# A change to a kernel

A Trainium2 kernel in raw Bass. Each change is traced through the code before it is run; then its result is given, and at the end why.

## The inputs

From the reference program:

~~~python
kernel_name = 'mk_conv_preact_d2_conv_nchw96_d9cb63'
~~~

The reference program's inputs, by name, type and shape:

~~~text
x: float32 [4, 96, 48, 48]
L0_conv_w1: float32 [192, 96]
L0_conv_b1: float32 [192]
L0_conv_w2: float32 [96, 192]
L0_conv_b2: float32 [96]
L0_conv_ln_w: float32 [96]
L0_conv_ln_b: float32 [96]
L1_conv_in_proj_w: float32 [384, 96]
L1_conv_conv_w: float32 [192, 1, 3, 3]
L1_conv_conv_b: float32 [192]
L1_conv_x_proj_w: float32 [4, 38, 192]
L1_conv_dt_proj_w: float32 [4, 192, 6]
L1_conv_dt_proj_b: float32 [4, 192]
L1_conv_A_log: float32 [4, 192, 16]
L1_conv_Ds: float32 [4, 192]
L1_conv_ln_g: float32 [192]
L1_conv_ln_b: float32 [192]
L1_conv_c1_w: float32 [384, 192, 1, 1]
L1_conv_c1_b: float32 [384]
L1_conv_bn1_g: float32 [384]
L1_conv_bn1_b: float32 [384]
L1_conv_bn1_m: float32 [384]
L1_conv_bn1_v: float32 [384]
L1_conv_c2_w: float32 [384, 1, 3, 3]
L1_conv_c2_b: float32 [384]
L1_conv_bn2_g: float32 [384]
L1_conv_bn2_b: float32 [384]
L1_conv_bn2_m: float32 [384]
L1_conv_bn2_v: float32 [384]
L1_conv_c3_w: float32 [96, 384, 1, 1]
L1_conv_c3_b: float32 [96]
L1_conv_se1_w: float32 [48, 96]
L1_conv_se1_b: float32 [48]
L1_conv_se2_w: float32 [96, 48]
L1_conv_se2_b: float32 [96]
~~~

## The kernel

This version passes the check below. Parts that the changes do not touch are left out, as marked.

~~~python
from contextlib import ExitStack
import concourse.bass as bass
from concourse import mybir
BATCH, C, H, W = 4, 96, 48, 48
L = H * W
E = 192
NSTATE = 16
RANK = 6
TOPK = 8
HALF_WIN = 6
ROWS = 8
CH = ROWS * W
NCH = L // CH
TQ_Y, TQ_X = 8, 16
KEY_Y, KEY_X = TQ_Y + 2 * HALF_WIN, TQ_X + 2 * HALF_WIN
KEYS = KEY_Y * KEY_X
KC = 4 * KEY_X
NKC = KEYS // KC
NT_Y, NT_X = H // TQ_Y, W // TQ_X
TILES = NT_Y * NT_X
PADW = W + 2
PADN = PADW * PADW
QS = 6
PC = L // 3
PC_CUTS = [(0, 512), (512, PC - 512)]
RUNS = 3 * QS
PIECES = RUNS * NSTATE
RING = 8
BLOCK = 4
Y_BANK, B_BANK, C_BANK = 0, 2, (4, 6)
DT_AT = 4
LN_1E12 = 27.631021115928547
CUB_SCALE = 3 ** -0.5
LOG_MARGIN = 6e-8
NEG = -1e30
XR = 2 * RANK
def key_origin(i, j):
    return (min(max(TQ_Y * i - HALF_WIN, 0), H - KEY_Y), min(max(TQ_X * j - HALF_WIN, 0), W - KEY_X))
def kind(i, n):
    return 0 if i == 0 else (2 if i == n - 1 else 1)
PACK = [("ident", 128), ("gmean", C), ("mean96", C), ("sum96", C), ("mean192", 128),
# ... lines 42 to 47 left out
BACK = [("c1a", 2 * E), ("c1bm", 2 * E), ("c3", 3 * C), ("se1", E // 4), ("se2", E // 2)]
def columns(table):
    at, out = 0, {}
    for name, width in table:
        out[name] = (at, width)
        at += width
    return out, at
PCOL, PWIDTH = columns(PACK)
BCOL, BWIDTH = columns(BACK)
XPM = 96 + XR
XPW = 3 * 4 * XPM
class Signal:
    def __init__(self, ctx, nc, name, per=1):
        self.sem = ctx.enter_context(nc.semaphore(name))
        self.per = per
    def at(self, b, k=None):
        return b * self.per + (self.per if k is None else k)
def build(nc, x, pack, back, xpw, masks, maskq, sels, out):
    f32, bf16 = mybir.dt.float32, mybir.dt.bfloat16
    ALU, ACT, AX = mybir.AluOpType, mybir.ActivationFunctionType, mybir.AxisListType
    with ExitStack() as ctx:
        def sb(name, shape, dt=f32):
            return ctx.enter_context(nc.sbuf_tensor(name, shape, dt))
        def sig(name, per=1):
            return Signal(ctx, nc, name, per)
        PK = sb("packed_weights", [128, PWIDTH])
        SEL = sb("state_selectors", [96, 3 * NSTATE * 128], bf16)
        MQ = sb("window_query_rows", [24, 128], bf16)
        X1 = sb("x_after_layer0", [C, L])
        XS = [sb(f"scan_input_{g}", [128, L]) for g in range(3)]
        PBC = sb("b_c_split_rows", [96, 4, L], bf16)
        RD = sb("dt_rows", [32 + XR, L])
        U = sb("work", [128, 5 * L + 2 * RING * PC + L])
        TW = sb("softplus_w", [128, L])
        TL = sb("softplus_l", [128, L])
        SM = sb("small", [128, 128])
        CARRY = sb("scan_state", [128, NSTATE])
        NA = sb("neg_a", [128, QS * NSTATE])
        PS = ctx.enter_context(nc.psum_tensor("psum", [128, 8, 512], f32))
        def w(name, rows=128, lo=0, n=None):
            at, width = PCOL[name]
            return PK[0:rows, at + lo:at + lo + (width - lo if n is None else n)]
        def wb(name, rows=128, lo=0, n=None):
            at, width = BCOL[name]
            return TW[0:rows, at + lo:at + lo + (width - lo if n is None else n)]
        def u(at, width=L, rows=128):
            return U[0:rows, at:at + width]
        def two_banks(bank):
            return PS[:, bank:bank + 2, :].rearrange("p a n -> p (a n)")[:, 0:PC]
        def piece_at(r):
            q, i = divmod(r, 3)
            return (2 - i if q % 2 else i) * PC
        def chunked(ap):
            return ap.rearrange("p (a b) -> p a b", b=CH)
        def image(ap):
            return ap.rearrange("p (h w) -> p h w", w=W)
        def image_t(ap):
            return ap.rearrange("p (w h) -> p h w", h=H)
        def ps6(rows, lo=0):
            return PS[lo:lo + rows, 0:NCH, 0:CH]
        def ps_rows(rows, lo=0):
            return ps6(rows, lo).rearrange("p a (r w) -> p a r w", w=W)
        def interior(pad):
            v = pad.rearrange("p (h w) -> p h w", w=PADW)[:, 1:1 + H, 1:1 + W]
            return v.rearrange("p (a r) w -> p a r w", r=ROWS)
        def one(name, rows=C, at=0):
            return w(name, rows, at, 1)
        def small(k, rows=C, n=1):
            return SM[0:rows, k:k + n]
        BN_STATS = 0
        MV, VC, DM, MG, STD, RSTD = 36, 38, 39, 40, 42, 44
# ... lines 119 to 121 left out
        CT = 104
        EPS5, ONE, CUBB, CUBC, LEAST = 120, 121, 122, 123, 124
        XG, XN, XL, SQ, NR, DD = (k * L for k in range(6))
        HID = [3 * L, 4 * L]
        at = 6 * L
# ... lines 127 to 131 left out
        assert at <= 11 * L
        def tb(name, t, rows=128):
            a, width = tile_at[name]
            return u(a + (t % 2) * width, width, rows)
        MK = PBC[0:24, 0:3, :].rearrange("p a n -> p (a n)")[:, 0:9 * KEYS]
        X0 = XS[0][0:C, :]
        FG = 0
        PAD = [L, L + PADN]
        FDIAG = L + 2 * PADN
        ACC = FDIAG + 9 * 128
        R1 = ACC + L
        T2 = R1 + L
        XP = T2 + L // 2
        assert XP + XPW <= 11 * L
        mid = u(T2, L // 2, 96).bitcast(bf16)
        G = [k * PC for k in range(RING)]
        A = [(RING + k) * PC for k in range(RING)]
        top = 2 * RING * PC
        DL = [top, top + L]
        CS = [top + 2 * L, top + 3 * L]
        UX = top + 4 * L
        YS = top + 5 * L
        YA, YB, SA, SBQ, SD = (k * L for k in range(5))
        PAD2 = [5 * L + k * PADN for k in range(3)]
        ZG = PAD2[2] + PADN
        BDIAG = ZG + L
        assert BDIAG + 9 * 128 <= 6 * L + 2 * RING * PC
        MIX = [4 * L, 3 * L, 2 * L]
        T3, OUT = 0, L
# ... lines 161 to 178 left out
                                        "agg_psum", "enhanced"))
        hid_psum, hid_ready, ffn_psum, x1_part, x1_ready = (sig(n, p) for n, p in (
            ("hidden_psum", 2), ("hidden", 2), ("ffn_psum", 1), ("x1_partial", 1), ("x1", 1)))
        pad_zero, fdiag, xi_psum, xi_pad, conv_psum, xs_ready = (sig(n, p) for n, p in (
            ("pads_zero", 1), ("conv_diag", 1), ("xi_psum", 2), ("xi_padded", 2), ("conv_psum", 1),
            ("scan_inputs", 4)))
        xp_psum, hi_ready, r1_ready, mid_ready, mid_moved, lo_ready, rd_ready = (sig(n, p) for n, p in (
            ("x_proj_psum", 4), ("split_hi", 4), ("split_rest", 4), ("split_mid", 4), ("split_mid_moved", 4),
            ("split_lo", 4), ("dt_rows_ready", 2)))
        dt_psum, dt_sb, sp_abs, sp_exp, sp_square, sp_ln, sp_quad, sp_cubic, sp_log1p, dlt_ready, cs_ready, \
            ux_ready = (sig(n, p) for n, p in (
                ("dt_psum", QS * 3), ("dt_raw", QS * 3), ("softplus_abs", QS), ("softplus_exp", QS),
                ("softplus_square", QS), ("softplus_ln", QS), ("softplus_quadratic", QS), ("softplus_cubic", QS),
                ("softplus_log1p", QS), ("dlt", QS), ("dlt_cumsum", QS), ("dlt_x", QS)))
        a_ready, g_ready, gu_ready, b_full, b_used, scanned, carried, c_full, ch_ready, y_added = (
# ... lines 194 to 210 left out
        LOADS = 3 * 16
        CONSTS = 2
        def alone(eng, *waits):
            for signal, count in waits:
                eng.wait_ge(signal.sem, count)
            eng.sem_inc(settled[eng.engine].sem, 1)
        block = ctx.enter_context(nc.Block())
        @block.sync
        def _(sp):
# ... lines 220 to 222 left out
            with sp.Fori(0, BATCH) as b:
                alone(sp, (batch_free, batch_free.at(b)))
                sp.dma_start(X0, x[bass.ds(b * C, C), :]).then_inc(x_in.sem, 16)
                sp.dma_start(MK, masks).then_inc(mask_in.sem, 16)
                sp.wait_ge(x1_ready.sem, x1_ready.at(b))
                sp.dma_start(u(XP, XPW), xpw).then_inc(xpw_in.sem, 16)
                sp.wait_ge(y_out.sem, y_out.at(b))
                sp.dma_start(TW[:, 0:BWIDTH], back).then_inc(back_in.sem, 16)
                alone(sp, (out_ready, out_ready.at(b)))
                sp.dma_start(out[bass.ds(b * C, C), :], u(OUT, L, C)).then_inc(stored.sem, 16)
# ... lines 233 to 236 left out
        def _(pool):
# ... lines 238 to 241 left out
            with pool.Fori(0, BATCH) as b:
                xn_img, xg_img = image(u(XN, L, C)), image(u(XG, L, C))
                def copies(t):
                    i, j = divmod(t, NT_X)
                    ky, kx = key_origin(i, j)
                    alone(pool, *([(kt_psum, kt_psum.at(b, t - 1))] if t >= 2 else []))
                    nc.gpsimd.tensor_copy(tb("query", t, C).rearrange("p (h w) -> p h w", w=TQ_X),
                                          xn_img[:, TQ_Y * i:TQ_Y * (i + 1), TQ_X * j:TQ_X * (j + 1)])\
                        .then_inc(q_ready.sem, 1)
                    nc.gpsimd.tensor_copy(tb("keys", t, C).rearrange("p (h w) -> p h w", w=KEY_X),
                                          xg_img[:, ky:ky + KEY_Y, kx:kx + KEY_X]).then_inc(k_ready.sem, 1)
                pool.wait_ge(xn_ready.sem, xn_ready.at(b))
                copies(0)
                for t in range(TILES):
                    if t + 1 < TILES:
                        copies(t + 1)
                    pool.wait_ge(exp2_ready.sem, exp2_ready.at(b, t + 1))
                    nc.gpsimd.tensor_tensor(tb("wts", t), tb("exp", t), tb("wts", t), ALU.subtract)\
                        .then_inc(wts_ready.sem, 1)
                alone(pool, (x1_ready, x1_ready.at(b)))
                nc.gpsimd.memset(u(PAD[0], 2 * PADN), 0.0).then_inc(pad_zero.sem, 1)
                for k in range(4):
                    alone(pool, (mid_ready, mid_ready.at(b, k + 1)))
                    nc.gpsimd.tensor_copy(PBC[32:64, k, :], mid[32:64, :]).then_inc(mid_moved.sem, 1)
                def cubic(q):
                    pool.wait_ge(sp_quad.sem, sp_quad.at(b, q + 1))
                    nc.gpsimd.tensor_tensor(TW[:, :], TW[:, :], u(CS[q % 2]), ALU.mult).then_inc(sp_cubic.sem, 1)
                def save_state(r, n):
                    q, i = divmod(r, 3)
                    t = b * PIECES + r * NSTATE + n
                    k = n % RING
                    alone(pool, (scanned, t + 1))
                    last = G[k] + (0 if q % 2 else PC - 1)
                    nc.gpsimd.tensor_copy(CARRY[:, n:n + 1], U[:, last:last + 1]).then_inc(carried.sem, 1)
                cubic(0)
                pending = []
                for r in range(RUNS):
                    q, i = divmod(r, 3)
                    if i == 0:
                        pool.wait_ge(dlt_ready.sem, dlt_ready.at(b, q + 1))
                        if q >= 1:
                            pool.wait_ge(gu_ready.sem, gu_ready.at(b, r * NSTATE))
                        nc.gpsimd.tensor_tensor(u(UX), u(DL[q % 2]), XS[q // 2][:, :], ALU.mult)\
                            .then_inc(ux_ready.sem, 1)
                        pool.wait_ge(ux_ready.sem, ux_ready.at(b, q + 1))
                    if i == 1 and q + 1 < QS:
                        cubic(q + 1)
                    at = piece_at(r)
                    for n in range(NSTATE):
                        t = b * PIECES + r * NSTATE + n
                        pool.wait_ge(g_ready.sem, t + 1)
                        gk = u(G[n % RING], PC)
                        nc.gpsimd.tensor_tensor(gk, gk, u(UX + at, PC), ALU.mult).then_inc(gu_ready.sem, 1)
                        pending.append((r, n))
                        if len(pending) > 3:
# ... lines 297 to 299 left out
                alone(pool, (ys_psum, ys_psum.at(b, 1)))
                nc.gpsimd.memset(u(PAD2[0], 3 * PADN), 0.0).then_inc(pad2_zero.sem, 1)
        @block.scalar
        def _(act):
            f = nc.scalar.activation
            act.wait_ge(loaded.sem, LOADS)
            act.wait_ge(setup_v.sem, 1)
            f(small(CT, 128, 3), w("bn1v"), ACT.Sqrt, bias=small(EPS5, 128)).then_inc(setup_a.sem, 1)
            f(small(CT + 3, 128, 3), w("bn2v"), ACT.Sqrt, bias=small(EPS5, 128)).then_inc(setup_a.sem, 1)
            f(NA[:, :], w("alog"), ACT.Copy, scale=-1.0).then_inc(setup_a.sem, 1)
            act.wait_ge(ready.sem, CONSTS)
            act.wait_ge(setup_a.sem, 3)
            with act.Fori(0, BATCH) as b:
                def group_norm(l):
                    act.wait_ge(gn_var.sem, gn_var.at(b, l + 1))
                    f(small(STD), PS[0:C, 7, 1:2], ACT.Sqrt, bias=small(EPS5)).then_inc(gn_std.sem, 1)
                def inverse_root(dst, src, bias, ln, done):
                    f(chunked(dst), src, ACT.Ln, bias=bias).then_inc(ln.sem, 1)
                    act.wait_ge(ln.sem, ln.at(b))
                    f(dst, dst, ACT.Exp, scale=-0.5).then_inc(done.sem, 1)
                group_norm(0)
                act.wait_ge(xg_ready.sem, xg_ready.at(b, 1))
                f(u(SQ, L, C), u(XG, L, C), ACT.Square).then_inc(sq_ready.sem, 1)
                act.wait_ge(ssq_ready.sem, ssq_ready.at(b))
                inverse_root(u(NR, L, C), ps6(C), small(LEAST), nrm_ln, nrm_inv)
                act.wait_ge(dev_ready.sem, dev_ready.at(b))
                f(u(SQ, L, C), u(DD, L, C), ACT.Square).then_inc(dsq_ready.sem, 1)
                act.wait_ge(lvar_ready.sem, lvar_ready.at(b))
                act.wait_ge(xn_ready.sem, xn_ready.at(b))
                inverse_root(u(NR, L, C), ps6(C), small(EPS5), lvar_ln, linv)
                for t in range(TILES):
                    p = t % 2
                    m8, nm = small(T_M8 + 8 * p, 128, 8), small(T_NM + p, 128)
                    act.wait_ge(m8_ready.sem, m8_ready.at(b, t + 1))
                    f(nm, m8[:, 0:1], ACT.Copy, scale=-1.0).then_inc(nm_ready.sem, 1)
                    act.wait_ge(nm_ready.sem, nm_ready.at(b, t + 1))
                    if t >= 2:
# ... lines 337 to 342 left out
                    f(tb("exp", t).rearrange("p (a n) -> p a n", a=2), PS[:, 2 * p:2 * p + 2, 0:KEYS // 2],
                      ACT.Exp, bias=nm).then_inc(exp_ready.sem, 1)
                    if t >= 2:
                        act.wait_ge(wt_psum.sem, wt_psum.at(b, t - 1))
                    f(tb("wts", t), tb("rest", t), ACT.Exp, bias=nm).then_inc(exp2_ready.sem, 1)
                    act.wait_ge(kt_psum.sem, kt_psum.at(b, t + 1))
                    if t >= 2:
                        act.wait_ge(agg_psum.sem, agg_psum.at(b, t - 1))
                    f(tb("keysT", t, KC), PS[0:KC, 6, 0:NKC * C], ACT.Copy).then_inc(kt_sb.sem, 1)
                for k in range(2):
                    act.wait_ge(hid_psum.sem, hid_psum.at(b, k + 1))
                    f(chunked(u(HID[k], L, C)), ps6(C), ACT.Relu, bias=one("b1", C, k)).then_inc(hid_ready.sem, 1)
                group_norm(1)
                act.wait_ge(pad_zero.sem, pad_zero.at(b))
                for k in range(2):
                    act.wait_ge(xi_psum.sem, xi_psum.at(b, k + 1))
                    f(interior(u(PAD[k], PADN)), ps_rows(128), ACT.Copy).then_inc(xi_pad.sem, 1)
                act.wait_ge(fconv.sem, fconv.at(b))
                f(XS[2][0:64, :], u(ACC, L, 64), ACT.Silu, bias=one("convb", 64, 1)).then_inc(xs_ready.sem, 1)
                f(image_t(XS[2][64:128, :]), image(U[64:128, ACC:ACC + L]), ACT.Silu,
                  bias=PK[64:128, PCOL["convb"][0] + 1:PCOL["convb"][0] + 2]).then_inc(xs_ready.sem, 1)
                act.wait_ge(conv_psum.sem, conv_psum.at(b))
                f(chunked(XS[0][:, :]), ps6(128), ACT.Silu, bias=one("convb", 128, 0)).then_inc(xs_ready.sem, 1)
                f(XS[1][:, :].rearrange("p (w a r) -> p a r w", a=NCH, r=ROWS), ps_rows(128), ACT.Silu,
                  bias=one("convb", 128, 0)).then_inc(xs_ready.sem, 1)
                for k in range(4):
                    act.wait_ge(xp_psum.sem, xp_psum.at(b, k + 1))
                    f(chunked(PBC[:, k, :]), ps6(96), ACT.Copy).then_inc(hi_ready.sem, 1)
                    if k % 2 == 0:
                        s = k // 2
                        f(chunked(RD[32 * s:32 * s + XR, :]), ps6(XR, 96), ACT.Copy).then_inc(rd_ready.sem, 1)
                    act.wait_ge(r1_ready.sem, r1_ready.at(b, k + 1))
                    if k >= 1:
                        act.wait_ge(mid_moved.sem, mid_moved.at(b, k))
                        act.wait_ge(lo_ready.sem, lo_ready.at(b, k))
                    f(mid, u(R1, L, 96), ACT.Copy).then_inc(mid_ready.sem, 1)
                def softplus(q):
                    p = q % 2
                    for j in range(3):
                        act.wait_ge(dt_psum.sem, dt_psum.at(b, q * 3 + j + 1))
                        f(u(DL[p] + j * PC, PC), two_banks(C_BANK[j % 2]), ACT.Identity,
                          bias=one("dtb", 128, q)).then_inc(dt_sb.sem, 1)
                    act.wait_ge(dt_sb.sem, dt_sb.at(b, (q + 1) * 3))
                    if q >= 2:
                        act.wait_ge(cs_ready.sem, cs_ready.at(b, q - 1))
                    f(u(CS[p]), u(DL[p]), ACT.Abs).then_inc(sp_abs.sem, 1)
                    act.wait_ge(sp_abs.sem, sp_abs.at(b, q + 1))
                    f(u(CS[p]), u(CS[p]), ACT.Exp, scale=-1.0).then_inc(sp_exp.sem, 1)
                    act.wait_ge(sp_exp.sem, sp_exp.at(b, q + 1))
                    if q >= 1:
                        act.wait_ge(dlt_ready.sem, dlt_ready.at(b, q))
                    f(TW[:, :], u(CS[p]), ACT.Square, bias=small(CUBB, 128), scale=CUB_SCALE)\
                        .then_inc(sp_square.sem, 1)
                    f(TL[:, :], u(CS[p]), ACT.Ln, bias=small(ONE, 128)).then_inc(sp_ln.sem, 1)
                    act.wait_ge(sp_square.sem, sp_square.at(b, q + 1))
                    f(TW[:, :], TW[:, :], ACT.Identity, bias=small(CUBC, 128)).then_inc(sp_quad.sem, 1)
                act.wait_ge(lo_ready.sem, lo_ready.at(b))
                softplus(0)
                for r in range(RUNS):
                    q, i = divmod(r, 3)
                    at = piece_at(r)
                    if i == 0:
                        act.wait_ge(dlt_ready.sem, dlt_ready.at(b, q + 1))
                        act.wait_ge(cs_ready.sem, cs_ready.at(b, q + 1))
                    def decay(n):
                        t = b * PIECES + r * NSTATE + n
                        act.wait_ge(y_added.sem, t + 1)
                        f(u(A[n % RING], PC), u(DL[q % 2] + at, PC), ACT.Exp,
                          scale=NA[:, q * NSTATE + n:q * NSTATE + n + 1]).then_inc(a_ready.sem, 1)
                    def guard(n):
                        t = b * PIECES + r * NSTATE + n
                        act.wait_ge(carried.sem, t + 1)
                        if r * NSTATE + n >= RING:
                            act.wait_ge(ch_ready.sem, ch_ready.at(b, r * NSTATE + n + 1 - RING))
                        f(u(G[n % RING], PC), u(CS[q % 2] + at, PC), ACT.Sigmoid,
                          scale=NA[:, q * NSTATE + n:q * NSTATE + n + 1], bias=small(LNC, 128))\
                            .then_inc(g_ready.sem, 1)
# ... lines 420 to 428 left out
                act.wait_ge(ys_psum.sem, ys_psum.at(b, 1))
                f(chunked(u(YA)), ps6(128), ACT.Identity, bias=small(DSUM, 128)).then_inc(ys_sb.sem, 1)
                act.wait_ge(ys_psum.sem, ys_psum.at(b, 2))
                f(chunked(u(YB, L, 64)), ps6(64), ACT.Identity, bias=small(DSUM + 1, 64)).then_inc(ys_sb.sem, 1)
                act.wait_ge(yd_ready.sem, yd_ready.at(b, 1))
                f(u(SA), u(YA), ACT.Square).then_inc(ysq_ready.sem, 1)
                act.wait_ge(yd_ready.sem, yd_ready.at(b, 2))
                f(u(SBQ, L, 64), u(YB, L, 64), ACT.Square).then_inc(ysq_ready.sem, 1)
                act.wait_ge(yvar_psum.sem, yvar_psum.at(b))
                inverse_root(u(SD), ps6(128), small(EPS5, 128), yvar_ln, yinv)
                act.wait_ge(pad2_zero.sem, pad2_zero.at(b))
                for k in range(3):
                    act.wait_ge(c1_psum.sem, c1_psum.at(b, k + 1))
                    f(interior(u(PAD2[k], PADN)), ps_rows(128), ACT.Relu, bias=small(B1C + k, 128),
                      scale=small(S1 + k, 128)).then_inc(c1_pad.sem, 1)
                for k in range(3):
                    if k < 2:
# ... lines 446 to 461 left out
        def _(pe):
# ... lines 463 to 466 left out
            def plane(lhs_rhs, rows, done, lo=0):
                for c in range(NCH):
                    for k, (lhs, rhs) in enumerate(lhs_rhs):
                        last = mm(PS[lo:lo + rows, c, 0:CH], lhs, rhs(c), start=(k == 0),
                                  stop=(k == len(lhs_rhs) - 1))
                last.then_inc(done.sem, 1)
            def cut(ap):
                return lambda c: ap[:, c * CH:(c + 1) * CH]
            def turned(ap):
                v = ap.rearrange("p (w h) -> p h w", h=H)
                return lambda c: v[:, c * ROWS:(c + 1) * ROWS, :]
            def taps(pad, diag):
                v = pad.rearrange("p (h w) -> p h w", w=PADW)
                return [(diag[:, k * 128:(k + 1) * 128],
                         lambda c, k=k: v[:, c * ROWS + k // 3:c * ROWS + k // 3 + ROWS, k % 3:k % 3 + W])
                        for k in range(9)]
            with pe.Fori(0, BATCH) as b:
                def group_norm(l):
                    pe.wait_ge(gn_mv.sem, gn_mv.at(b, l + 1))
                    mm(PS[0:C, 7, 0:1], w("gmean", C), small(MV), start=True, stop=True).then_inc(gn_mean.sem, 1)
                    pe.wait_ge(gn_vc.sem, gn_vc.at(b, l + 1))
                    mm(PS[0:C, 7, 1:2], w("gmean", C), small(VC), start=True, stop=True).then_inc(gn_var.sem, 1)
# ... lines 489 to 498 left out
                for t in range(TILES + 1):
# ... lines 500 to 514 left out
                    if t >= 1:
# ... lines 516 to 520 left out
                        for k in range(NKC):
                            last = mm(PS[0:KC, 4 + k // 4, (k % 4) * 128:(k % 4) * 128 + 128],
                                      tb("wts", r)[:, k * KC:(k + 1) * KC], tb("diag", r), start=True, stop=True)
                        last.then_inc(wt_psum.sem, 1)
                    if t < TILES:
                        if t >= 1:
                            pe.wait_ge(kt_sb.sem, kt_sb.at(b, t))
                        for k in range(NKC):
                            last = nc.tensor.transpose(PS[0:KC, 6, k * C:(k + 1) * C],
                                                       tb("keys", t, C)[:, k * KC:(k + 1) * KC],
                                                       w("ident", C, 0, C))
                        last.then_inc(kt_psum.sem, 1)
                    if t >= 1:
                        pe.wait_ge(wt_sb.sem, wt_sb.at(b, r + 1))
# ... lines 535 to 537 left out
                        for k in range(NKC):
                            last = mm(PS[0:C, 7, 0:128], tb("keysT", r, KC)[:, k * C:(k + 1) * C],
                                      tb("wtsT", r, KC)[:, k * 128:(k + 1) * 128], start=(k == 0),
                                      stop=(k == NKC - 1))
                        last.then_inc(agg_psum.sem, 1)
                pe.wait_ge(enh_ready.sem, enh_ready.at(b))
                for k in range(2):
# ... lines 545 to 553 left out
                plane([(w("in_b", C), cut(u(FG, L, C)))], 128, xi_psum)
                pe.wait_ge(xi_pad.sem, xi_pad.at(b, 2))
                pe.wait_ge(fdiag.sem, fdiag.at(b))
                plane(taps(u(PAD[0], PADN), u(FDIAG, 9 * 128)), 128, conv_psum)
                pe.wait_ge(xs_ready.sem, xs_ready.at(b, 4))
                pe.wait_ge(xpw_in.sem, b * 16 + 16)
                for k in range(4):
                    m = XPM if k % 2 == 0 else 96
                    if k >= 1:
                        pe.wait_ge(r1_ready.sem, r1_ready.at(b, k))
                        pe.wait_ge(rd_ready.sem, rd_ready.at(b, (k + 1) // 2))
                    plane([(u(XP + (g * 4 + k) * XPM, m), cut(XS[g][:, :])) for g in range(3)], m, xp_psum)
                def dt_product(q, j):
                    g, s = divmod(q, 2)
                    for c0, cw in PC_CUTS:
                        last = mm(PS[:, C_BANK[j % 2] + c0 // 512, 0:cw],
                                  PK[32 * s:32 * s + XR, PCOL["dtw"][0] + g * 128:PCOL["dtw"][0] + (g + 1) * 128],
                                  RD[32 * s:32 * s + XR, j * PC + c0:j * PC + c0 + cw], start=True, stop=True)
                    last.then_inc(dt_psum.sem, 1)
                def broadcast(r, n, which, bank, done):
                    g, s = divmod(r // 3, 2)
                    at = piece_at(r)
                    for c0, cw in PC_CUTS:
                        last = mm(PS[:, bank + c0 // 512, 0:cw],
                                  SEL[:, (g * NSTATE + n) * 128:(g * NSTATE + n + 1) * 128],
                                  PBC[:, 2 * s + which, at + c0:at + c0 + cw], start=True, stop=True)
                    last.then_inc(done.sem, 1)
                pe.wait_ge(rd_ready.sem, rd_ready.at(b))
                pe.wait_ge(lo_ready.sem, lo_ready.at(b))
                pe.wait_ge(mid_moved.sem, mid_moved.at(b))
                for j in range(3):
                    if j == 2:
                        pe.wait_ge(dt_sb.sem, dt_sb.at(b, 1))
                    dt_product(0, j)
                broadcast(0, 0, 0, B_BANK, b_full)
                pe.wait_ge(dt_sb.sem, dt_sb.at(b, 3))
                broadcast(0, 0, 1, C_BANK[0], c_full)
                for r in range(RUNS):
                    q, i = divmod(r, 3)
                    for n in range(NSTATE):
                        t = r * NSTATE + n
                        if t + 1 < PIECES:
# ... lines 596 to 601 left out
                            if i == 0 and q + 1 < QS and 0 <= j < 3:
                                pe.wait_ge(dt_sb.sem, dt_sb.at(b, (q + 1) * 3 + j + 1))
                            broadcast(r1, n1, 1, C_BANK[(t + 1) % 2], c_full)
                        pe.wait_ge(ch_ready.sem, ch_ready.at(b, t + 1))
                        if n == 0 and r >= 1:
                            pe.wait_ge(y_out.sem, y_out.at(b, r))
                        for c0, cw in PC_CUTS:
                            last = mm(PS[:, Y_BANK + c0 // 512, 0:cw], ident,
                                      u(A[n % RING] + c0, cw), start=(n == 0), stop=(n == NSTATE - 1),
                                      skip_group_check=True)
                        last.then_inc(y_added.sem, 1)
                        if i == 0 and q + 1 < QS and DT_AT <= n < DT_AT + 3:
                            dt_product(q + 1, n - DT_AT)
                pe.wait_ge(y_out.sem, y_out.at(b))
                plane([(ident, cut(XS[0][:, :])), (ident, turned(XS[1][:, :]))], 128, ys_psum)
                pe.wait_ge(ys_sb.sem, ys_sb.at(b, 1))
                plane([(ident[:, 0:64], cut(XS[2][:, :])), (ident[:, 64:128], turned(XS[2][:, :]))], 64, ys_psum)
                pe.wait_ge(ys_sb.sem, ys_sb.at(b, 2))
                plane([(w("mean192"), cut(u(YA))), (w("mean192", 64), cut(u(YB, L, 64)))], 128, ymu_psum)
# ... lines 621 to 647 left out
        def _(dve):
# ... lines 649 to 677 left out
            with dve.Fori(0, BATCH) as b:
# ... lines 679 to 705 left out
                dve.wait_ge(linv.sem, linv.at(b))
                v.tensor_tensor(u(XL, L, C), u(DD, L, C), u(NR, L, C), ALU.mult).then_inc(lnorm.sem, 1)
                dve.wait_ge(lnorm.sem, lnorm.at(b))
                v.tensor_scalar(u(XL, L, C), u(XL, L, C), one("ln0w"), one("ln0b"), ALU.mult, ALU.add)\
# ... lines 710 to 712 left out
                for t in range(TILES + 1):
# ... lines 714 to 738 left out
                    if t >= 1:
                        dve.wait_ge(agg_psum.sem, agg_psum.at(b, r + 1))
                        dst = xl_img[:, TQ_Y * i:TQ_Y * (i + 1), TQ_X * j:TQ_X * (j + 1)]
                        v.tensor_tensor(dst, dst, PS[0:C, 7, 0:128].rearrange("p (h w) -> p h w", w=TQ_X),
                                        ALU.add).then_inc(enh_ready.sem, 1)
                dve.wait_ge(enh_ready.sem, enh_ready.at(b))
                dve.wait_ge(ffn_psum.sem, ffn_psum.at(b))
                v.scalar_tensor_tensor(out=chunked(X1[:, :]), in0=ps6(C), scalar=one("b2"), in1=chunked(u(XL, L, C)),
                                       op0=ALU.add, op1=ALU.add).then_inc(x1_part.sem, 1)
                dve.wait_ge(x1_part.sem, x1_part.at(b))
                v.tensor_tensor(X1[:, :], X1[:, :], X0, ALU.add).then_inc(x1_ready.sem, 1)
                dve.wait_ge(x1_ready.sem, x1_ready.at(b))
                def diagonals(at, weights, done):
                    v.tensor_tensor(u(at, 9 * 128).rearrange("p (k m) -> p k m", k=9),
                                    w("ident").unsqueeze(1).broadcast_to([128, 9, 128]),
                                    weights.unsqueeze(2).broadcast_to([128, 9, 128]), ALU.mult)\
                        .then_inc(done.sem, 1)
                def depthwise(acc, pad, weights, lo, tap, done):
                    pv = pad.rearrange("p (h w) -> p h w", w=PADW)
                    for k in range(9):
                        src, wk = pv[:, k // 3:k // 3 + H, k % 3:k % 3 + W], weights[:, k:k + 1]
                        if k == 0:
                            v.tensor_scalar(image(acc), src, wk, None, ALU.mult).then_inc(tap.sem, 1)
                        else:
                            dve.wait_ge(tap.sem, tap.at(b, lo + k))
                            v.scalar_tensor_tensor(out=image(acc), in0=src, scalar=wk, in1=image(acc),
                                                   op0=ALU.mult, op1=ALU.add)\
                                .then_inc(tap.sem if k < 8 else done.sem, 1)
                group_norm(1, X1[:, :], u(FG, L, C))
                diagonals(FDIAG, w("convw", 128, 0, 9), fdiag)
                dve.wait_ge(xi_pad.sem, xi_pad.at(b, 2))
                depthwise(u(ACC), u(PAD[1], PADN), w("convw", 128, 9, 9), 0, ftap, fconv)
                for k in range(4):
                    dve.wait_ge(hi_ready.sem, hi_ready.at(b, k + 1))
                    if k >= 1:
                        dve.wait_ge(mid_ready.sem, mid_ready.at(b, k))
                        dve.wait_ge(lo_ready.sem, lo_ready.at(b, k))
                    v.tensor_tensor(chunked(u(R1, L, 96)), ps6(96), chunked(PBC[:, k, :]), ALU.subtract)\
                        .then_inc(r1_ready.sem, 1)
                    dve.wait_ge(mid_ready.sem, mid_ready.at(b, k + 1))
                    dve.wait_ge(r1_ready.sem, r1_ready.at(b, k + 1))
                    v.tensor_tensor(PBC[64:96, k, :], U[64:96, R1:R1 + L], mid[64:96, :], ALU.subtract)\
                        .then_inc(lo_ready.sem, 1)
                def log1p(q):
                    dve.wait_ge(sp_cubic.sem, sp_cubic.at(b, q + 1))
                    dve.wait_ge(sp_ln.sem, sp_ln.at(b, q + 1))
                    v.scalar_tensor_tensor(out=TL[:, :], in0=TL[:, :], scalar=LOG_MARGIN, in1=TW[:, :],
                                           op0=ALU.add, op1=ALU.min).then_inc(sp_log1p.sem, 1)
                def dlt_and_cumsum(q):
                    p = q % 2
                    dve.wait_ge(sp_log1p.sem, sp_log1p.at(b, q + 1))
                    v.scalar_tensor_tensor(out=u(DL[p]), in0=u(DL[p]), scalar=0.0, in1=TL[:, :],
                                           op0=ALU.max, op1=ALU.add).then_inc(dlt_ready.sem, 1)
                    dve.wait_ge(dlt_ready.sem, dlt_ready.at(b, q + 1))
                    d, o = u(DL[p]), u(CS[p])
                    if q % 2:
                        d, o = d[:, ::-1], o[:, ::-1]
                    v.tensor_tensor_scan(o, d, d, 0.0, ALU.add, ALU.max).then_inc(cs_ready.sem, 1)
                def y_run(r):
                    at = piece_at(r)
                    dve.wait_ge(y_added.sem, b * PIECES + (r + 1) * NSTATE + RING)
                    if r // 3 % 2 == 0:
                        v.tensor_copy(u(YS + at, PC), two_banks(Y_BANK)).then_inc(y_out.sem, 1)
                    else:
                        dve.wait_ge(y_out.sem, y_out.at(b, 3 * (r // 3)))
                        v.tensor_tensor(XS[r // 6][:, at:at + PC], u(YS + at, PC), two_banks(Y_BANK), ALU.add)\
                            .then_inc(y_out.sem, 1)
                log1p(0)
                dlt_and_cumsum(0)
                for r in range(RUNS):
                    q, i = divmod(r, 3)
                    for n in range(NSTATE):
# ... lines 811 to 813 left out
                        dve.wait_ge(b_full.sem, b_full.at(b, t + 1))
                        v.tensor_tensor(gk, gk, two_banks(B_BANK), ALU.mult).then_inc(b_used.sem, 1)
                        dve.wait_ge(b_used.sem, b_used.at(b, t + 1))
                        dve.wait_ge(a_ready.sem, a_ready.at(b, t + 1))
# ... lines 818 to 859 left out
def kernel(**inputs):
# ... lines 861 to 869 left out
    def put(table, arr, name, value, lo=0, row=0):
        value = value.reshape(value.shape[0], -1)
        at, width = table[name]
        assert lo + value.shape[1] <= width
        arr[row:row + value.shape[0], at + lo:at + lo + value.shape[1]] = value
    def P(name, value, lo=0, row=0):
        put(PCOL, pk, name, value, lo, row)
# ... lines 877 to 901 left out
    cw = l1["conv_w"].reshape(E, 9)
# ... lines 903 to 974 left out
    args = [nc.dram_tensor(f"in_{n}", v.shape, mybir.dt.from_np(v.dtype), kind="ExternalInput").ap()
            for n, v in arrays.items()]
    out = nc.dram_tensor("out", (BATCH * C, L), mybir.dt.float32, kind="ExternalOutput").ap()
# ... lines 978 to 981 left out
~~~

## The check

Each version is built for the chip and then run in the instruction-level simulator with its race detector on. The run must end, and the outputs must be finite and agree with the reference within bounds. A version can fail by a data race, a semaphore race, a deadlock, NaN or inf, wrong values, a read of memory that it has not written, or a refusal by the build. The simulator fills memory that was never written with NaN and refuses most reads of bytes that still belong to an earlier tile.

## Change 1, to the kernel above

~~~diff
--- before.py
+++ after.py
@@ -28,6 +28,7 @@
 RING = 8
 BLOCK = 4
 Y_BANK, B_BANK, C_BANK = 0, 2, (4, 6)
+DT_BANK = 6
 DT_AT = 4
 LN_1E12 = 27.631021115928547
 CUB_SCALE = 3 ** -0.5
@@ -101,6 +102,10 @@
             return ap.rearrange("p (a b) -> p a b", b=CH)
         def image(ap):
             return ap.rearrange("p (h w) -> p h w", w=W)
+        def half(h):
+            return slice(h * L // 2, (h + 1) * L // 2)
+        def ps3(rows, h, lo=0):
+            return PS[lo:lo + rows, 3 * h:3 * h + 3, 0:CH]
         def image_t(ap):
             return ap.rearrange("p (w h) -> p h w", h=H)
         def ps6(rows, lo=0):
@@ -139,10 +144,8 @@
         PAD = [L, L + PADN]
         FDIAG = L + 2 * PADN
         ACC = FDIAG + 9 * 128
-        R1 = ACC + L
-        T2 = R1 + L
-        XP = T2 + L // 2
-        assert XP + XPW <= 11 * L
+        R1 = 0
+        T2 = ACC + L
         mid = u(T2, L // 2, 96).bitcast(bf16)
         G = [k * PC for k in range(RING)]
         A = [(RING + k) * PC for k in range(RING)]
@@ -151,6 +154,8 @@
         CS = [top + 2 * L, top + 3 * L]
         UX = top + 4 * L
         YS = top + 5 * L
+        XP = YS
+        assert T2 + L // 2 <= top
         YA, YB, SA, SBQ, SD = (k * L for k in range(5))
         PAD2 = [5 * L + k * PADN for k in range(3)]
         ZG = PAD2[2] + PADN
@@ -182,9 +187,9 @@
         pad_zero, fdiag, xi_psum, xi_pad, conv_psum, xs_ready = (sig(n, p) for n, p in (
             ("pads_zero", 1), ("conv_diag", 1), ("xi_psum", 2), ("xi_padded", 2), ("conv_psum", 1),
             ("scan_inputs", 4)))
-        xp_psum, hi_ready, r1_ready, mid_ready, mid_moved, lo_ready, rd_ready = (sig(n, p) for n, p in (
-            ("x_proj_psum", 4), ("split_hi", 4), ("split_rest", 4), ("split_mid", 4), ("split_mid_moved", 4),
-            ("split_lo", 4), ("dt_rows_ready", 2)))
+        xp_psum, hi_ready, r1_ready, mid_ready, mid_placed, lo_ready, rd_ready = (sig(n, p) for n, p in (
+            ("x_proj_psum", 8), ("split_hi", 8), ("split_rest", 8), ("split_mid", 8), ("split_mid_placed", 8),
+            ("split_lo", 8), ("dt_rows_ready", 4)))
         dt_psum, dt_sb, sp_abs, sp_exp, sp_square, sp_ln, sp_quad, sp_cubic, sp_log1p, dlt_ready, cs_ready, \
             ux_ready = (sig(n, p) for n, p in (
                 ("dt_psum", QS * 3), ("dt_raw", QS * 3), ("softplus_abs", QS), ("softplus_exp", QS),
@@ -260,9 +265,6 @@
                         .then_inc(wts_ready.sem, 1)
                 alone(pool, (x1_ready, x1_ready.at(b)))
                 nc.gpsimd.memset(u(PAD[0], 2 * PADN), 0.0).then_inc(pad_zero.sem, 1)
-                for k in range(4):
-                    alone(pool, (mid_ready, mid_ready.at(b, k + 1)))
-                    nc.gpsimd.tensor_copy(PBC[32:64, k, :], mid[32:64, :]).then_inc(mid_moved.sem, 1)
                 def cubic(q):
                     pool.wait_ge(sp_quad.sem, sp_quad.at(b, q + 1))
                     nc.gpsimd.tensor_tensor(TW[:, :], TW[:, :], u(CS[q % 2]), ALU.mult).then_inc(sp_cubic.sem, 1)
@@ -365,39 +367,61 @@
                 f(chunked(XS[0][:, :]), ps6(128), ACT.Silu, bias=one("convb", 128, 0)).then_inc(xs_ready.sem, 1)
                 f(XS[1][:, :].rearrange("p (w a r) -> p a r w", a=NCH, r=ROWS), ps_rows(128), ACT.Silu,
                   bias=one("convb", 128, 0)).then_inc(xs_ready.sem, 1)
-                for k in range(4):
-                    act.wait_ge(xp_psum.sem, xp_psum.at(b, k + 1))
-                    f(chunked(PBC[:, k, :]), ps6(96), ACT.Copy).then_inc(hi_ready.sem, 1)
-                    if k % 2 == 0:
-                        s = k // 2
-                        f(chunked(RD[32 * s:32 * s + XR, :]), ps6(XR, 96), ACT.Copy).then_inc(rd_ready.sem, 1)
-                    act.wait_ge(r1_ready.sem, r1_ready.at(b, k + 1))
-                    if k >= 1:
-                        act.wait_ge(mid_moved.sem, mid_moved.at(b, k))
-                        act.wait_ge(lo_ready.sem, lo_ready.at(b, k))
-                    f(mid, u(R1, L, 96), ACT.Copy).then_inc(mid_ready.sem, 1)
-                def softplus(q):
+                def raw_dt(q, j, bank):
+                    act.wait_ge(dt_psum.sem, dt_psum.at(b, q * 3 + j + 1))
+                    f(u(DL[q % 2] + j * PC, PC), two_banks(bank), ACT.Identity,
+                      bias=one("dtb", 128, q)).then_inc(dt_sb.sem, 1)
+                def softplus_exp(q):
                     p = q % 2
-                    for j in range(3):
-                        act.wait_ge(dt_psum.sem, dt_psum.at(b, q * 3 + j + 1))
-                        f(u(DL[p] + j * PC, PC), two_banks(C_BANK[j % 2]), ACT.Identity,
-                          bias=one("dtb", 128, q)).then_inc(dt_sb.sem, 1)
                     act.wait_ge(dt_sb.sem, dt_sb.at(b, (q + 1) * 3))
                     if q >= 2:
                         act.wait_ge(cs_ready.sem, cs_ready.at(b, q - 1))
                     f(u(CS[p]), u(DL[p]), ACT.Abs).then_inc(sp_abs.sem, 1)
                     act.wait_ge(sp_abs.sem, sp_abs.at(b, q + 1))
                     f(u(CS[p]), u(CS[p]), ACT.Exp, scale=-1.0).then_inc(sp_exp.sem, 1)
+                def softplus_square(q):
                     act.wait_ge(sp_exp.sem, sp_exp.at(b, q + 1))
                     if q >= 1:
                         act.wait_ge(dlt_ready.sem, dlt_ready.at(b, q))
-                    f(TW[:, :], u(CS[p]), ACT.Square, bias=small(CUBB, 128), scale=CUB_SCALE)\
+                    f(TW[:, :], u(CS[q % 2]), ACT.Square, bias=small(CUBB, 128), scale=CUB_SCALE)\
                         .then_inc(sp_square.sem, 1)
-                    f(TL[:, :], u(CS[p]), ACT.Ln, bias=small(ONE, 128)).then_inc(sp_ln.sem, 1)
                     act.wait_ge(sp_square.sem, sp_square.at(b, q + 1))
                     f(TW[:, :], TW[:, :], ACT.Identity, bias=small(CUBC, 128)).then_inc(sp_quad.sem, 1)
+                def softplus_ln(q):
+                    f(TL[:, :], u(CS[q % 2]), ACT.Ln, bias=small(ONE, 128)).then_inc(sp_ln.sem, 1)
+                def softplus(q):
+                    for j in range(3):
+                        raw_dt(q, j, C_BANK[j % 2])
+                    softplus_exp(q)
+                    softplus_square(q)
+                    softplus_ln(q)
+                for j in range(9):
+                    if j < 8:
+                        k, h = divmod(j, 2)
+                        act.wait_ge(xp_psum.sem, xp_psum.at(b, j + 1))
+                        f(chunked(PBC[:, k, half(h)]), ps3(96, h), ACT.Copy).then_inc(hi_ready.sem, 1)
+                        if k % 2 == 0:
+                            f(chunked(RD[16 * k:16 * k + XR, half(h)]), ps3(XR, h, 96), ACT.Copy)\
+                                .then_inc(rd_ready.sem, 1)
+                    if j >= 1:
+                        k, h = divmod(j - 1, 2)
+                        act.wait_ge(r1_ready.sem, r1_ready.at(b, j))
+                        if j >= 3:
+                            act.wait_ge(lo_ready.sem, lo_ready.at(b, j - 2))
+                        f(mid[64:96, half(h)], U[64:96, R1 + h * L // 2:R1 + (h + 1) * L // 2], ACT.Copy)\
+                            .then_inc(mid_ready.sem, 1)
+                        f(PBC[32:64, k, half(h)], U[32:64, R1 + h * L // 2:R1 + (h + 1) * L // 2], ACT.Copy)\
+                            .then_inc(mid_placed.sem, 1)
+                    if 2 <= j < 5:
+                        raw_dt(0, j - 2, DT_BANK)
+                    if j == 4:
+                        softplus_exp(0)
+                    if j == 5:
+                        softplus_square(0)
+                    if j == 6:
+                        softplus_ln(0)
                 act.wait_ge(lo_ready.sem, lo_ready.at(b))
-                softplus(0)
+                act.wait_ge(mid_placed.sem, mid_placed.at(b))
                 for r in range(RUNS):
                     q, i = divmod(r, 3)
                     at = piece_at(r)
@@ -557,19 +581,31 @@
                 plane(taps(u(PAD[0], PADN), u(FDIAG, 9 * 128)), 128, conv_psum)
                 pe.wait_ge(xs_ready.sem, xs_ready.at(b, 4))
                 pe.wait_ge(xpw_in.sem, b * 16 + 16)
-                for k in range(4):
-                    m = XPM if k % 2 == 0 else 96
-                    if k >= 1:
-                        pe.wait_ge(r1_ready.sem, r1_ready.at(b, k))
-                        pe.wait_ge(rd_ready.sem, rd_ready.at(b, (k + 1) // 2))
-                    plane([(u(XP + (g * 4 + k) * XPM, m), cut(XS[g][:, :])) for g in range(3)], m, xp_psum)
-                def dt_product(q, j):
+                def dt_product(q, j, bank):
                     g, s = divmod(q, 2)
                     for c0, cw in PC_CUTS:
-                        last = mm(PS[:, C_BANK[j % 2] + c0 // 512, 0:cw],
+                        last = mm(PS[:, bank + c0 // 512, 0:cw],
                                   PK[32 * s:32 * s + XR, PCOL["dtw"][0] + g * 128:PCOL["dtw"][0] + (g + 1) * 128],
                                   RD[32 * s:32 * s + XR, j * PC + c0:j * PC + c0 + cw], start=True, stop=True)
                     last.then_inc(dt_psum.sem, 1)
+                for j in range(8):
+                    k, h = divmod(j, 2)
+                    m = XPM if k % 2 == 0 else 96
+                    if j >= 2:
+                        pe.wait_ge(r1_ready.sem, r1_ready.at(b, j - 1))
+                        if k % 2 == 1:
+                            pe.wait_ge(rd_ready.sem, rd_ready.at(b, j - 1 if k == 1 else j - 3))
+                    for c in range(3 * h, 3 * h + 3):
+                        for g in range(3):
+                            last = mm(PS[0:m, c, 0:CH], u(XP + (g * 4 + k) * XPM, m),
+                                      XS[g][:, c * CH:(c + 1) * CH], start=(g == 0), stop=(g == 2))
+                    last.then_inc(xp_psum.sem, 1)
+                    if 2 <= j < 5:
+                        if j == 2:
+                            pe.wait_ge(rd_ready.sem, rd_ready.at(b, 2))
+                        else:
+                            pe.wait_ge(dt_sb.sem, dt_sb.at(b, j - 2))
+                        dt_product(0, j - 2, DT_BANK)
                 def broadcast(r, n, which, bank, done):
                     g, s = divmod(r // 3, 2)
                     at = piece_at(r)
@@ -578,15 +614,10 @@
                                   SEL[:, (g * NSTATE + n) * 128:(g * NSTATE + n + 1) * 128],
                                   PBC[:, 2 * s + which, at + c0:at + c0 + cw], start=True, stop=True)
                     last.then_inc(done.sem, 1)
-                pe.wait_ge(rd_ready.sem, rd_ready.at(b))
                 pe.wait_ge(lo_ready.sem, lo_ready.at(b))
-                pe.wait_ge(mid_moved.sem, mid_moved.at(b))
-                for j in range(3):
-                    if j == 2:
-                        pe.wait_ge(dt_sb.sem, dt_sb.at(b, 1))
-                    dt_product(0, j)
+                pe.wait_ge(mid_placed.sem, mid_placed.at(b))
+                pe.wait_ge(dt_sb.sem, dt_sb.at(b, 3))
                 broadcast(0, 0, 0, B_BANK, b_full)
-                pe.wait_ge(dt_sb.sem, dt_sb.at(b, 3))
                 broadcast(0, 0, 1, C_BANK[0], c_full)
                 for r in range(RUNS):
                     q, i = divmod(r, 3)
@@ -611,7 +642,7 @@
                                       skip_group_check=True)
                         last.then_inc(y_added.sem, 1)
                         if i == 0 and q + 1 < QS and DT_AT <= n < DT_AT + 3:
-                            dt_product(q + 1, n - DT_AT)
+                            dt_product(q + 1, n - DT_AT, C_BANK[(n - DT_AT) % 2])
                 pe.wait_ge(y_out.sem, y_out.at(b))
                 plane([(ident, cut(XS[0][:, :])), (ident, turned(XS[1][:, :]))], 128, ys_psum)
                 pe.wait_ge(ys_sb.sem, ys_sb.at(b, 1))
@@ -742,11 +773,11 @@
                         v.tensor_tensor(dst, dst, PS[0:C, 7, 0:128].rearrange("p (h w) -> p h w", w=TQ_X),
                                         ALU.add).then_inc(enh_ready.sem, 1)
                 dve.wait_ge(enh_ready.sem, enh_ready.at(b))
+                v.tensor_tensor(X1[:, :], u(XL, L, C), X0, ALU.add).then_inc(x1_part.sem, 1)
                 dve.wait_ge(ffn_psum.sem, ffn_psum.at(b))
-                v.scalar_tensor_tensor(out=chunked(X1[:, :]), in0=ps6(C), scalar=one("b2"), in1=chunked(u(XL, L, C)),
-                                       op0=ALU.add, op1=ALU.add).then_inc(x1_part.sem, 1)
                 dve.wait_ge(x1_part.sem, x1_part.at(b))
-                v.tensor_tensor(X1[:, :], X1[:, :], X0, ALU.add).then_inc(x1_ready.sem, 1)
+                v.scalar_tensor_tensor(out=chunked(X1[:, :]), in0=ps6(C), scalar=one("b2"), in1=chunked(X1[:, :]),
+                                       op0=ALU.add, op1=ALU.add).then_inc(x1_ready.sem, 1)
                 dve.wait_ge(x1_ready.sem, x1_ready.at(b))
                 def diagonals(at, weights, done):
                     v.tensor_tensor(u(at, 9 * 128).rearrange("p (k m) -> p k m", k=9),
@@ -768,17 +799,21 @@
                 diagonals(FDIAG, w("convw", 128, 0, 9), fdiag)
                 dve.wait_ge(xi_pad.sem, xi_pad.at(b, 2))
                 depthwise(u(ACC), u(PAD[1], PADN), w("convw", 128, 9, 9), 0, ftap, fconv)
-                for k in range(4):
-                    dve.wait_ge(hi_ready.sem, hi_ready.at(b, k + 1))
-                    if k >= 1:
-                        dve.wait_ge(mid_ready.sem, mid_ready.at(b, k))
-                        dve.wait_ge(lo_ready.sem, lo_ready.at(b, k))
-                    v.tensor_tensor(chunked(u(R1, L, 96)), ps6(96), chunked(PBC[:, k, :]), ALU.subtract)\
-                        .then_inc(r1_ready.sem, 1)
-                    dve.wait_ge(mid_ready.sem, mid_ready.at(b, k + 1))
-                    dve.wait_ge(r1_ready.sem, r1_ready.at(b, k + 1))
-                    v.tensor_tensor(PBC[64:96, k, :], U[64:96, R1:R1 + L], mid[64:96, :], ALU.subtract)\
-                        .then_inc(lo_ready.sem, 1)
+                for j in range(9):
+                    if j < 8:
+                        k, h = divmod(j, 2)
+                        dve.wait_ge(hi_ready.sem, hi_ready.at(b, j + 1))
+                        if j >= 2:
+                            dve.wait_ge(mid_placed.sem, mid_placed.at(b, j - 1))
+                            dve.wait_ge(lo_ready.sem, lo_ready.at(b, j - 1))
+                        v.tensor_tensor(chunked(u(R1 + h * L // 2, L // 2, 96)), ps3(96, h),
+                                        chunked(PBC[:, k, half(h)]), ALU.subtract).then_inc(r1_ready.sem, 1)
+                    if j >= 1:
+                        k, h = divmod(j - 1, 2)
+                        dve.wait_ge(mid_ready.sem, mid_ready.at(b, j))
+                        dve.wait_ge(r1_ready.sem, r1_ready.at(b, j))
+                        v.tensor_tensor(PBC[64:96, k, half(h)], U[64:96, R1 + h * L // 2:R1 + (h + 1) * L // 2],
+                                        mid[64:96, half(h)], ALU.subtract).then_inc(lo_ready.sem, 1)
                 def log1p(q):
                     dve.wait_ge(sp_cubic.sem, sp_cubic.at(b, q + 1))
                     dve.wait_ge(sp_ln.sem, sp_ln.at(b, q + 1))
~~~

### Trace

1. Hunks in order.
 - `DT_BANK = 6`: a new bank pair, 6 and 7.
 - `half`, `ps3`: column halves, and banks 0-2 or 3-5.
 - `R1` moves to 0, `T2` to `ACC + L`, `XP` to `YS`.
 - Signals: seven split signals get 8 or 4 increments per batch; `mid_moved` becomes `mid_placed`.
 - Pool: four `PBC[32:64]` copies go, with their `alone` waits.
 - ACT: `softplus` is cut into parts; a 9-trip loop writes PBC, RD, mid, DL[0], CS[0], TW and TL.
 - PE: 8 half projections with `dt_product(0, ..)` interleaved; end waits change; the later `dt_product` gets a bank argument.
 - DVE: the X1 sum is reordered; a 9-trip loop makes R1 and lo.

2. Addresses in U. L=2304, PADN=2500, PC=768. PAD is 2304 and 4804, FDIAG 7304, ACC 8456..10760, mid 10760..11912, and top = 12288, so the assert holds. DL[0] is 12288..14592, CS[0] 16896..19200, UX 21504..23808, YS 23808..26112. XPW = 3*4*108 = 1296, so XP is 23808..25104, inside U's width 6L+12288 = 26112. None of the early writes (DL[0], CS[0]) touches ACC, mid or XP.

3. Does R1 at 0..2304 hit a live FG? FG is read by the two xi products. DVE passes `dve.wait_ge(xi_pad.sem, xi_pad.at(b, 2))` before the first R1 write, and ACT made xi_pad after xi_psum. FG is dead by then.

4. Can the XP load overwrite attention tiles? SP waits `x1_ready`. Its final instruction follows `ffn_psum` and the last `enh_ready`, which follows `agg_psum` and so every tile product. Some tile users are left out (lines 714-738), but they feed that chain. At the other end, YS is first written by y_run, behind `y_added`, which PE posts after all projections. Closed at both ends.

5. X1. The first sum `u(XL) + X0` needs enh_ready, waited just above; X0 is still the input, since XS[0] is rewritten only after the convolution. The second reads `ps6(C)` after ffn_psum and X1 after `x1_part`. PE only reads XL meanwhile. The in-place element order is equal, and only one input is in PSUM. The sum is the same up to rounding.

6. Shapes. A half is 1152 columns = 3 chunks of 384; `ps3(96, h)` is [96,3,384] and `chunked(PBC[:, k, half(h)])` matches. mid is bf16 [96,2304], so `mid[64:96, half(h)]` fits. `RD[16 * k ...]` for k=0 and 2 starts at 0 and 32, equal to `32 * s`. The narrow bf16 outputs go to SBUF, and operands start at partitions 0, 32, 64 or 96.

7. PSUM reuse by the projections. j=0,1 write banks 0-5 after `xs_ready.at(b, 4)`, so the conv result is read. j=2 rewrites banks 0-2: it waits r1 1 (DVE read item 0, itself after hi 1) and rd 1 for rows 96-107. j=3: r1 2, rd 2. j=4: r1 3; item 2 had no RD part. j=6: r1 5, rd j-3 = 3. j=7: r1 6, rd 4. Every reader is covered. ACT may read rows 96-107 while DVE reads rows 0-95 of one bank; by the Trainium skill's PSUM page, different 32-partition quadrants of one bank do not collide.

8. Is the first dt product fed? `dt_product(0, 1)` reads RD columns 768..1536, across both halves. PE waits `rd_ready.at(b, 2)` at j=2 before any of them. Banks 6 and 7: group_norm and attention are long read, because DVE and ACT used them before FG. At j=3 PE waits dt_sb 1, at j=4 dt_sb 2, so bank 6 is read before each rewrite. A 512 cut and a 256 cut each stay in one bank.

9. ACT against DVE, by hand.
 - j=0: ACT hi 1, rd 1; DVE waits hi 1, makes r1 1.
 - j=1: ACT hi 2, rd 2, waits r1 1, writes mid and PBC[32:64] of item 0. DVE waits hi 2, makes r1 2, then waits mid 1 and r1 1, and makes lo 1.
 - j=2: DVE waits placed 1 and lo 1 before rewriting R1 half 0; mid 1 was waited in j=1, so both ACT reads are done.
 - j=3: ACT waits lo 1 before rewriting mid half 0, whose last reader was lo 1.
 - j=7: DVE needs placed 6, lo 6; ACT needs lo 5.
 - j=8: both finish item 7, giving mid, placed and lo 8.
 Is hi read before ACT overwrites PBC[32:64]? ACT has waited `r1_ready.at(b, j)`. lo writes rows 64:96 after its own r1 wait.

10. Is PBC's middle row group the same value? Formerly bf16(R1) went to mid and was copied; now bf16(R1) goes straight to PBC. lo still subtracts mid's bf16. The three-way split holds.

11. Cycle search. ACT j=2 ends on dt_psum 1; PE posts it after xp 3 and rd 2, which ACT posted in j=1. PE's r1 1 came from DVE j=0. ACT j=3 needs xp 4; PE posts it before its dt_sb 1 wait, and r1 2 comes from DVE j=1. DVE j=2 needs hi 3, posted early in ACT j=2, then mid 2, posted before raw_dt. ACT j=4 gets dt_psum 3 after dt_sb 2. The softplus parts in ACT j=5,6 wait only for ACT's own softplus signals. Pool's `cubic(0)` waits sp_quad; DVE's log1p(0) waits sp_cubic and sp_ln after its loop. No cycle.

12. Softplus. TW for q=0 carried the previous batch's back weights; their products precede that batch's output. For q>=1 Ln now follows Identity, but the dlt_ready wait guarding TL is earlier on ACT in `softplus_square`. sp_exp is waited there too, and for q=0 in trip 5 before trip 6. DVE rewrites CS[0] after sp_cubic and sp_ln, so its readers are done.

13. Removed waits. PE dropped `rd_ready.at(b)`, which is now met at j=7 as 4. mid_moved is replaced by `mid_placed.at(b)` = 8. Before the broadcasts into banks 2-5, lo 8 covers DVE and rd 4 the RD reads; bank 6 is covered by dt_sb 3. The first G writes over R1 follow ACT's waits for lo and mid_placed; A[6] and A[7] over mid follow lo 8. Pool's removed `alone` calls also drop `settled` increments; no printed line waits on a fixed settled count.

14. Pool and UX. `u(UX)` at 21504..23808 stops exactly at XP's start and is written after dlt_ready, so no overlap with the weights.

15. Weighing. No fault was found. The riskiest new access is DVE's rewrite of an R1 half while ACT may still read it for `PBC[32:64]`; `dve.wait_ge(mid_placed.sem, mid_placed.at(b, j - 1))` closes it. What remains is unseen tile and settled lines. The forecast is a pass.

Verdict before the run: it passes the check (chance of passing: 88 in 100).

### Result

The version passed the check.

## Why change 1 passed

A near version failed with a data race:

~~~text
RaceCondition: Single-core race (core 0)
WRITE(work) without proper synchronization with prior op READ(work) which is Activation instruction #145, but this WRITE is only synchronized with Activation instructions through #144.
Prior Instruction I-2733 : ACT Activation out=[dt.bfloat16@b_c_split_rows_set+302976:[[9216, 32], [1, 1152]]] in=[dt.float32@work_set+836736:[[26112, 32], [1, 1152]], 0, 1, 0] func=ActivationFunctionType.Copy  update:S[split_mid_placed]++1
[cut]
~~~

From that version to this one:

~~~diff
--- before.py
+++ after.py
@@ -422,4 +422,5 @@
                         softplus_ln(0)
                 act.wait_ge(lo_ready.sem, lo_ready.at(b))
+                act.wait_ge(mid_placed.sem, mid_placed.at(b))
                 for r in range(RUNS):
                     q, i = divmod(r, 3)
~~~

The tightest place is the end of the split. `R1 = 0` puts the rest rows at U columns 0..2304, and `G = [k * PC for k in range(RING)]` reuses them: G[1] is 768..1536 and G[2] is 1536..2304.

ACT's last read of R1 is the item 7 copy into `PBC[32:64, k, half(h)]`, which increments `mid_placed`; DVE's last read is its item 7 subtraction, which increments `lo_ready`. The message fits it exactly: 302976 = 32*9216 + 3*2304 + 1152, so k=3 and h=1; 836736 = 32*26112 + 1152, so it reads columns 1152..2304.

The near version had only `act.wait_ge(lo_ready.sem, lo_ready.at(b))` between the split loop and the loop over runs. lo 8 follows DVE's wait on `mid_ready` 8, incremented by the copy just before the placed one. That matches "only synchronized with Activation instructions through #144", one short of #145. The added `act.wait_ge(mid_placed.sem, mid_placed.at(b))` covers that copy's read.

The writer is cut; likely it is ACT's own `guard(1)`, the first G write reaching column 1152. If so, ACT's issue order alone did not count for the race detector. The message and the repair show that a wait on the read's own increment was enough. The Trainium skill calls ScalarE's queue strict FIFO; whether the near version harms a chip was not run.

The trace in hindsight. Step 13 decided it: "The first G writes over R1 follow ACT's waits for lo and mid_placed" names the line that the near version lacked. It did not show that lo 8 alone stops at the mid copy. Step 15 ranked the DVE rewrite of an R1 half as riskiest; that rewrite is closed, while the near version broke at the G write. The cycle search of step 11 and the bank reuse of step 7 are settled for the simulator by the pass. Steps 4 and 12 rested partly on left-out lines, for the tile users and the `back` products.

To carry over. When a scratch buffer is moved under a ring that a later phase writes, list every last reader of the scratch and check that what the writer has waited on covers each one. A wait that comes back through another engine may cover only the instruction before the last read.
